# Division of the first weight-group transpose evacuation between the Scalar and Vector engines, with its semaphores

A Trainium2 kernel in raw Bass, reviewed for correctness before it was run.

## The reference

~~~python
import numpy as np
import jax
import jax.numpy as jnp
def _softmax(x, axis=-1):
    return jax.nn.softmax(x, axis=axis)
def _gelu(x):
    return jax.nn.gelu(x, approximate=True)
def _silu(x):
    return jax.nn.silu(x)
def _sigmoid(x):
    return jax.nn.sigmoid(x)
def _layernorm(x, axis=-1, eps=1e-05):
    m = jnp.mean(x, axis=axis, keepdims=True)
    v = jnp.var(x, axis=axis, keepdims=True)
    return (x - m) / jnp.sqrt(v + eps)
def _scatter_add(tgt, idx, src, axis=0):
    return tgt.at[idx].add(src)
def _segment_sum(src, seg, n):
    return jax.ops.segment_sum(src, seg, n)
kernel_name = 'mk_rec_standalone_d1_rec_r8_52ae2d'
def setup_inputs(seed: int=0):
    np.random.seed(seed)
    _w = jnp.asarray
    def _rec_inputs():
        import jax
        import jax.numpy as jnp
        _rk = jax.random.key(seed)
        r_inputs_A = -0.000292821 + 1.00034 * jax.random.normal(jax.random.fold_in(_rk, 1), (512, 32, 64), jnp.float32)
        r_inputs_B = -1.39393e-06 + 0.999914 * jax.random.normal(jax.random.fold_in(_rk, 2), (512, 32, 64), jnp.float32)
        return (r_inputs_A, r_inputs_B)
    r_inputs_A, r_inputs_B = _rec_inputs()
    def _L0_rec_setup():
        import jax, jax.numpy as jnp
        import numpy as np
        BATCH, F, E = (256, 32, 64)
        key = jax.random.key(seed)
        kA, kB, kW = jax.random.split(key, 3)
        inputs_A = jax.random.normal(kA, (BATCH, F, E), dtype=jnp.float32)
        inputs_B = jax.random.normal(kB, (BATCH, F, E), dtype=jnp.float32)
        W = jax.random.normal(kW, (F, E, E), dtype=jnp.float32) * (1.0 / np.sqrt(E))
        return {'inputs_A': inputs_A, 'inputs_B': inputs_B, 'W': W}
    _L0_rec_all = _L0_rec_setup()
    _L0_rec_in = {k: v for k, v in _L0_rec_all.items() if k in ('W',)}
    del _L0_rec_all
    return {'r_inputs_A': r_inputs_A, 'r_inputs_B': r_inputs_B, 'L0_rec_W': _L0_rec_in['W']}
def reference(r_inputs_A, r_inputs_B, L0_rec_W):
    import jax
    import jax.numpy as jnp
    def _L0_rec_ref(inputs_A, inputs_B, W):
        import jax, jax.numpy as jnp
        import numpy as np
        BATCH, F, E = (256, 32, 64)
        proj = jnp.einsum('bfe,fde->bfd', inputs_A, W)
        B_, F_, E_ = inputs_A.shape
        p = proj[:, :, None, :] * inputs_B[:, None, :, :]
        return p.reshape(B_, F_ * F_, E_)
    y = _L0_rec_ref(r_inputs_A, r_inputs_B, L0_rec_W)
    return y
_drawn_inputs = setup_inputs
def setup_inputs(seed=0):
    import zlib
    import numpy as np
    out = dict(_drawn_inputs(seed))
    spreads = {}
    factors = {}
    for name, (base, spread) in spreads.items():
        noise = np.random.default_rng([zlib.crc32(name.encode()), seed]).standard_normal(out[name].shape)
        drawn = base * np.exp(spread * noise) if base else spread * noise
        out[name] = jnp.asarray(drawn.astype(out[name].dtype))
    for name, factor in factors.items():
        out[name] = (out[name] * factor).astype(out[name].dtype)
    return out
~~~

## The kernel before

This version passed the check below.

~~~python
from contextlib import ExitStack
import concourse.bass as bass
from concourse import mybir
F32 = mybir.dt.float32
ALU = mybir.AluOpType
ACT = mybir.ActivationFunctionType
def projected_pairwise_products(nc: bass.Bass, A: bass.AP, B: bass.AP, W: bass.AP, out: bass.AP):
    BATCH, F, E = A.shape
    P = 128
    TILES = BATCH // P
    GF = 512 // E
    GROUPS = F // GF
    CF = 2
    CPG = GF // CF
    CHUNKS = F // CF
    SLOTS = 8
    ROUNDS = CHUNKS // SLOTS
    WR = GF * E // P
    H = P // E
    A_rows = A.rearrange("(t p) f e -> t p (f e)", p=P)
    B_rows = B.rearrange("(t p) f e -> p t (f e)", p=P)
    W_rows = W.rearrange("f d e -> (f d) e").rearrange("(q p r) e -> p q (r e)", p=P, r=WR)
    out_rows = out.rearrange("b r e -> b (r e)")
    CHUNK = CF * F * E
    with ExitStack() as ctx:
        def sb(name, shape):
            return ctx.enter_context(nc.sbuf_tensor(name, shape, F32))
        def sem(name):
            return ctx.enter_context(nc.semaphore(name))
        a_sb = sb("a_sb", [P, F * E])
        b_sb = sb("b_sb", [P, TILES, F * E])
        w_sb = sb("w_sb", [P, GROUPS, WR * E])
        wT = sb("wT", [E, GROUPS, P, WR])
        aT = sb("aT", [E, 2, GF // H, H, P])
        ident = sb("ident", [P, P])
        ring = sb("ring", [P, SLOTS, CHUNK])
        ps_aT = ctx.enter_context(nc.psum_tensor("ps_aT", [P, 2, GF // H, P], F32))
        ps_wT = ctx.enter_context(nc.psum_tensor("ps_wT", [P, 512], F32))
        ps_wT_rows = ps_wT[:, 0:WR // H * P].rearrange("x (m p) -> x m p", p=P)
        ps_proj = ctx.enter_context(nc.psum_tensor("ps_proj", [P, GROUPS, GF * E], F32))
        ident_zeroed = sem("ident_zeroed")
        ident_ready = sem("ident_ready")
        w_first_loaded = sem("w_first_loaded")
        w_rest_loaded = sem("w_rest_loaded")
        a_first_loaded = sem("a_first_loaded")
        a_rest_loaded = sem("a_rest_loaded")
        a_tile_loaded = sem("a_tile_loaded")
        b_first_loaded = sem("b_first_loaded")
        b_rest_loaded = sem("b_rest_loaded")
        wT_in_psum = sem("wT_in_psum")
        wT_copied = sem("wT_copied")
        aT_in_psum = sem("aT_in_psum")
        aT_copied = sem("aT_copied")
        proj_ready = sem("proj_ready")
        products_ready = sem("products_ready")
        stored = [sem(f"stored{s}") for s in range(SLOTS)]
        block = ctx.enter_context(nc.Block())
        @block.gpsimd
        def _(pool):
            nc.gpsimd.memset(ident[:], 0.0).then_inc(ident_zeroed, 1)
            pool.wait_ge(ident_zeroed, 1)
            nc.gpsimd.affine_select(out=ident[:], in_=ident[:], compare_op=ALU.not_equal, fill=1.0, base=0,
                                    pattern=[[-1, P]], channel_multiplier=1).then_inc(ident_ready, 1)
        @block.sync
        def _(sp):
            sp.dma_start(a_sb[:, 0:GF * E], A_rows[0, :, 0:GF * E]).then_inc(a_first_loaded, 16)
            sp.dma_start(b_sb[:, 0, :], B_rows[:, 0, :]).then_inc(b_first_loaded, 16)
            sp.dma_start(w_sb[:, 1:GROUPS, :], W_rows[:, 1:GROUPS, :]).then_inc(w_rest_loaded, 16)
            sp.dma_start(a_sb[:, GF * E:], A_rows[0, :, GF * E:]).then_inc(a_rest_loaded, 16)
            sp.dma_start(b_sb[:, 1:TILES, :], B_rows[:, 1:TILES, :]).then_inc(b_rest_loaded, 16)
            with sp.Fori(0, TILES) as t:
                for c in range(CHUNKS):
                    s = c % SLOTS
                    sp.wait_ge(products_ready, t * CHUNKS + c + 1)
                    sp.dma_start(out_rows[bass.ds(t * P, P), c * CHUNK:(c + 1) * CHUNK],
                                 ring[:, s, :]).then_inc(stored[s], 16)
            for s in range(SLOTS):
                sp.wait_ge(stored[s], 16 * TILES * ROUNDS)
        @block.scalar
        def _(act):
            def copy_aT(n, q, reused):
                act.wait_ge(aT_in_psum, n + 1)
                if reused:
                    act.wait_ge(proj_ready, n - 1)
                for h in range(H):
                    last = nc.scalar.activation(aT[:, q % 2, :, h, :], ps_aT[h * E:(h + 1) * E, q % 2, :, :], ACT.Copy)
                last.then_inc(aT_copied, 1)
            act.dma_start(w_sb[:, 0, :], W_rows[:, 0, :]).then_inc(w_first_loaded, 16)
            for q in range(GROUPS):
                act.wait_ge(wT_in_psum, q + 1)
                for h in range(H):
                    last = nc.scalar.activation(wT[:, q, :, h:WR:H].rearrange("e p m -> e m p"),
                                                ps_wT_rows[h * E:(h + 1) * E, :, :], ACT.Copy)
                last.then_inc(wT_copied, 1)
                copy_aT(q, q, q >= 2)
            with act.Fori(1, TILES) as t:
                act.wait_ge(aT_in_psum, t * GROUPS)
                act.dma_start(a_sb[:], A_rows[bass.ds(t, 1)].rearrange("o p x -> (o p) x")).then_inc(a_tile_loaded, 16)
                for q in range(GROUPS):
                    copy_aT(t * GROUPS + q, q, True)
        @block.tensor
        def _(pe):
            wT_cols = wT[:].rearrange("e q p r -> e (q p r)")
            def turn_W(q):
                if q >= 1:
                    pe.wait_ge(wT_copied, q)
                for m in range(WR // H):
                    last = nc.tensor.transpose(ps_wT_rows[:, m, :], w_sb[:, q, m * P:(m + 1) * P], ident[:])
                last.then_inc(wT_in_psum, 1)
            def turn_A(n, q, reused):
                if reused:
                    pe.wait_ge(aT_copied, n - 1)
                for j in range(GF // H):
                    f = q * GF + j * H
                    last = nc.tensor.transpose(ps_aT[:, q % 2, j, :], a_sb[:, f * E:(f + H) * E], ident[:])
                last.then_inc(aT_in_psum, 1)
            def project(n, q):
                pe.wait_ge(aT_copied, n + 1)
                for j in range(GF):
                    f = q * GF + j
                    last = nc.tensor.matmul(ps_proj[:, q, j * E:(j + 1) * E], aT[:, q % 2, j // H, j % H, :],
                                            wT_cols[:, f * E:(f + 1) * E], start=True, stop=True)
                last.then_inc(proj_ready, 1)
            pe.wait_ge(ident_ready, 1)
            for q in range(GROUPS):
                if q == 0:
                    pe.wait_ge(w_first_loaded, 16)
                if q == 1:
                    pe.wait_ge(w_rest_loaded, 16)
                turn_W(q)
                if q == 0:
                    pe.wait_ge(a_first_loaded, 16)
                if q == 1:
                    pe.wait_ge(a_rest_loaded, 16)
                turn_A(q, q, q >= 2)
                pe.wait_ge(wT_copied, q + 1)
                project(q, q)
            with pe.Fori(1, TILES) as t:
                pe.wait_ge(a_tile_loaded, 16 * t)
                for q in range(GROUPS):
                    turn_A(t * GROUPS + q, q, True)
                    pe.wait_ge(products_ready, (t - 1) * CHUNKS + (q + 1) * CPG)
                    project(t * GROUPS + q, q)
        @block.vector
        def _(dve):
            def multiply(t, c, reused):
                s, q, j = c % SLOTS, c // CPG, c % CPG
                if j == 0:
                    dve.wait_ge(proj_ready, t * GROUPS + q + 1)
                if reused:
                    dve.wait_ge(stored[s], (t * ROUNDS + c // SLOTS) * 16)
                proj = ps_proj[:, q, j * CF * E:(j + 1) * CF * E].rearrange("p (f o e) -> p f o e", f=CF, o=1)
                b = b_sb[:, bass.ds(t, 1), :].rearrange("p o (g e) -> p o g e", g=F)
                nc.vector.tensor_tensor(ring[:, s, :].rearrange("p (f g e) -> p f g e", f=CF, g=F),
                                        proj.to_broadcast([P, CF, F, E]), b.to_broadcast([P, CF, F, E]),
                                        ALU.mult).then_inc(products_ready, 1)
            dve.wait_ge(b_first_loaded, 16)
            for c in range(CHUNKS):
                multiply(0, c, c >= SLOTS)
            dve.wait_ge(b_rest_loaded, 16)
            with dve.Fori(1, TILES) as t:
                for c in range(CHUNKS):
                    multiply(t, c, True)
def kernel(r_inputs_A, r_inputs_B, L0_rec_W):
    import numpy as np
    import concourse.bacc as bacc
    from concourse.bass_utils import run_bass_kernel_spmd
    nc = bacc.Bacc("TRN2", target_bir_lowering=False, num_devices=1)
    arrays, args = {}, []
    for name, a in (("A", r_inputs_A), ("B", r_inputs_B), ("W", L0_rec_W)):
        arrays[name] = np.ascontiguousarray(a)
        args.append(nc.dram_tensor(name, arrays[name].shape, F32, kind="ExternalInput").ap())
    batch, features, width = arrays["A"].shape
    args.append(nc.dram_tensor("products", (batch, features * features, width), F32, kind="ExternalOutput").ap())
    projected_pairwise_products(nc, *args)
    return run_bass_kernel_spmd(nc, [arrays], core_ids=[0]).results[0]["products"]
~~~

## The change

The prologue turns each group of W on the tensor engine and copies it out of PSUM into `wT`. The Scalar engine did all four copies, and also has to evacuate the transposed A groups. The change hands the group 0 copy to the Vector engine, which is idle until the first projection, so the Scalar engine can start on `aT` at once and the first product comes earlier. Groups 1 to 3 stay on the Scalar engine, and `wT_copied` still counts groups in order.

~~~diff
--- before.py
+++ after.py
@@ -86,13 +86,14 @@
                     last = nc.scalar.activation(aT[:, q % 2, :, h, :], ps_aT[h * E:(h + 1) * E, q % 2, :, :], ACT.Copy)
                 last.then_inc(aT_copied, 1)
             act.dma_start(w_sb[:, 0, :], W_rows[:, 0, :]).then_inc(w_first_loaded, 16)
             for q in range(GROUPS):
-                act.wait_ge(wT_in_psum, q + 1)
-                for h in range(H):
-                    last = nc.scalar.activation(wT[:, q, :, h:WR:H].rearrange("e p m -> e m p"),
-                                                ps_wT_rows[h * E:(h + 1) * E, :, :], ACT.Copy)
-                last.then_inc(wT_copied, 1)
+                if q >= 1:
+                    act.wait_ge(wT_in_psum, q + 1)
+                    for h in range(H):
+                        last = nc.scalar.activation(wT[:, q, :, h:WR:H].rearrange("e p m -> e m p"),
+                                                    ps_wT_rows[h * E:(h + 1) * E, :, :], ACT.Copy)
+                    last.then_inc(wT_copied, 1)
                 copy_aT(q, q, q >= 2)
             with act.Fori(1, TILES) as t:
                 act.wait_ge(aT_in_psum, t * GROUPS)
                 act.dma_start(a_sb[:], A_rows[bass.ds(t, 1)].rearrange("o p x -> (o p) x")).then_inc(a_tile_loaded, 16)
@@ -153,8 +154,13 @@
                 b = b_sb[:, bass.ds(t, 1), :].rearrange("p o (g e) -> p o g e", g=F)
                 nc.vector.tensor_tensor(ring[:, s, :].rearrange("p (f g e) -> p f g e", f=CF, g=F),
                                         proj.to_broadcast([P, CF, F, E]), b.to_broadcast([P, CF, F, E]),
                                         ALU.mult).then_inc(products_ready, 1)
+            dve.wait_ge(wT_in_psum, 1)
+            for h in range(H):
+                last = nc.vector.tensor_copy(wT[:, 0, :, h:WR:H].rearrange("e p m -> e m p"),
+                                             ps_wT_rows[h * E:(h + 1) * E, :, :])
+            last.then_inc(wT_copied, 1)
             dve.wait_ge(b_first_loaded, 16)
             for c in range(CHUNKS):
                 multiply(0, c, c >= SLOTS)
             dve.wait_ge(b_rest_loaded, 16)
~~~

## The check

The check is the build for the chip, then a run in the instruction-level simulator with its race detector on. The run must end, and the outputs must be finite and agree with the reference within bounds. The ways it can end:

A. it passes
B. a data race: two accesses to the same memory (SBUF, PSUM or DRAM) that nothing orders, a PSUM bank conflict among them
C. a semaphore race: a wait that different increments can meet, or an increment or clear that is not ordered with a wait and can change what the wait sees
D. deadlock or hang: instructions wait on each other for ever, whether the build finds the cycle, the simulator stops, or the run times out
E. NaN or inf turns up in an output or on the way
F. wrong values: finite, but they differ from the reference by more than the check allows
G. a read of memory that was never written or still holds another tile's data, or an access out of bounds
H. the build refuses the kernel: no space, an operand or instruction that the hardware rules do not allow, or a check of the builder such as low-precision accumulation
I. the chip stops the program with an error

## The review, before the run

The numbers are TILES=4, GROUPS=4, GF=8, CHUNKS=16, CPG=4, SLOTS=8, ROUNDS=2, WR=4, H=2.

**`wT_copied`, now with two producers (highest risk).** DVE adds 1 for group 0, and ACT adds 1 for each of q=1..3. The total is 4, as before.
- PE waits for 1 before `project(0, 0)` and again in `turn_W(1)`. It waits for 2 before `project(1, 1)` and in `turn_W(2)`, and so on up to 4.
- An ACT increment could stand in for the DVE one only if ACT's q=1 copy could finish first. That copy sits behind `act.wait_ge(wT_in_psum, q + 1)`, that is 2.
- PE reaches 2 only by finishing `turn_W(1)`, which begins with `pe.wait_ge(wT_copied, q)` at q=1.
- The chain is DVE inc, PE wait, PE transposes, `wT_in_psum`=2, ACT wait, ACT inc. The two producers are strictly ordered, and each PE wait has one possible set of increments.

**`wT_in_psum`, now with two waiters.** DVE waits for 1 and ACT for 2, 3 and 4. PE cannot raise it to 2 until DVE has passed its wait and finished copying. ACT skipping the wait for 1 loses nothing, since its q=0 pass no longer touches `ps_wT` or `wT`.

**`ps_wT`.** PE writes group 0 and DVE reads it after `dve.wait_ge(wT_in_psum, 1)`. PE overwrites it only after `wT_copied` reaches 1. ACT's first read is of group 1, which is later still. No two engines are in this bank together.

**Neighbouring banks.** `ps_aT` is 2·4·128·4 = 4096 bytes, two banks. `ps_wT` is one and `ps_proj` is four, seven of eight in all. While DVE reads `ps_wT`, PE may write `ps_aT` and ACT may read it under `aT_in_psum`. Those are different banks from DVE's.

**`wT` group 0.** DVE writes it in two copies with the increment on the second. Vector instructions run in FIFO order, the same reliance the ACT version had. The second copy also starts its PSUM input in quadrant 2 where the first started in quadrant 0, so by the Trainium skill's VectorE page it is held until the first has finished. PE's first read is in `project(0, 0)`, after the wait for 1. Reads in later trips follow in PE order.

**Deadlock.** PE's `turn_W(0)` needs only `ident_ready` and `w_first_loaded`, neither of which comes from DVE. DVE copies before its first `proj_ready` wait, so PE can reach `project(0, 0)`. ACT's `copy_aT(0, 0, False)` needs only `aT_in_psum` ≥ 1, which PE posts before it waits for `wT_copied`. ACT then waits for `wT_in_psum` ≥ 2, which needs DVE but not ACT's own later work. No cycle exists.

**Shapes and legality.** The destination is [64, 2, 128] with steps 2 and 4 inside a partition. The source `ps_wT_rows[h * E:(h + 1) * E, :, :]` is [64, 2, 128]. Both are float32. Source partitions start at 0 or 64 and the destination at 0, as in the ACT copy. The copy has a single PSUM input, so the two-SBUF-input hang rule does not apply.

**Uninitialised reads.** WR//H = 2 transposes fill all 128 partitions and the 256 columns read. Over h=0 and h=1 the slices `h:WR:H` write r=0,2 and r=1,3, so group 0 is complete.

**Unchanged and sound.**
- `aT` reuse waits on `proj_ready` ≥ n−1.
- The ring waits for `(t * ROUNDS + c // SLOTS) * 16` on its own slot semaphore; the final wait is 16·4·2 = 128.
- `ps_proj` reuse waits on `products_ready`.
- `a_sb` reload waits on `aT_in_psum` ≥ 4t.

**Numerics.** A float32 `tensor_copy` replaces an ACT Copy of the same values.

The least trusted place is `wT_copied` with producers on two engines. The wait in `turn_W(1)` closes it.

Chances: A 94%, B 1.5%, C 2%, D 0.5%, E 0.2%, F 0.5%, G 0.3%, H 0.8%, I 0.2%.

Forecast: A.

## The result

The version passed the check.

## Which parts matter

Each of these was run through the same check:

- the change without its part at lines 90 to 94 (from `act.wait_ge(wT_in_psum, q + 1)`) of the kernel before: failed with a data race ("PsumBankConflict: PSUM bank conflict (core 0): Activation READ(ps_wT) and the earlier DVE READ(ps_wT) both use PSUM bank 2, partitions 0-31, and nothing orders them: the earlier instruction is DVE instruction #1 and engine Activation is only synchronized with DVE instructions through #0. Two engines may not access one 2048-byte PSUM bank within the same 32-partition quadrant at the same time, reads included and whether or not their bytes overlap (here partitions 0-63 on DVE and 0-63 on Activation): the bank is one single-ported RAM per partition and the ")
- the change without its part at lines 157 to 157 (from `dve.wait_ge(b_first_loaded, 16)`) of the kernel before: deadlocked ("DeadlockException: Deadlock detected! / simulate(): machine quiescent with 19 timeline(s) still parked — deadlock: /   core 0 I-218: parked on SemWait { wait: SyncWait { sync_type: semaphore, id: 109, ant_name: Some("wT_in_psum"), wait_mode: sem_ge_imm, wait_value: Some(2), wait_reg: None }, receive_overhead_ns: 8 }")

## Why

The change moves one PSUM evacuation to another engine. The risks are two engines in one PSUM bank, and a semaphore with two producers.

**The bank of `ps_wT`.** `ps_aT` takes 2·4·128·4 = 4096 bytes per partition, so two banks, and `ps_wT` takes the next. That matches "PSUM bank 2" in the first run. Its accesses in the new version form a chain:
- PE transposes group 0, and `last.then_inc(wT_in_psum, 1)` raises the count to 1.
- DVE passes `dve.wait_ge(wT_in_psum, 1)`, reads both halves and raises `wT_copied` to 1.
- PE passes `pe.wait_ge(wT_copied, q + 1)` with q=0, projects, and only then enters `turn_W(1)`.
- `wT_in_psum` becomes 2, and ACT's first read of the bank follows `act.wait_ge(wT_in_psum, q + 1)` with q=1.

So DVE is finished with this bank before ACT starts on it. The guard `if q >= 1:` is what removes ACT from the group 0 stage.

The run without that part left both engines copying group 0, each after the same value 1. It failed with "Activation READ(ps_wT) and the earlier DVE READ(ps_wT) both use PSUM bank 2, partitions 0-31, and nothing orders them". Two reads were enough. Partitions 0-63 on both sides fit the h=0 slices of both engines, though the message does not name the weight group. That version would also have given `wT_copied` five increments, with two able to meet the first wait. The report stopped at the bank, so that fault was not shown.

**`wT_copied`.** DVE adds 1 for group 0 and ACT adds 1 for each of groups 1 to 3, four in all, which matches the largest wait of 4. Each increment can come only after PE has consumed the one before it, because the next copy needs the next transpose. No wait can be met by the wrong engine's increment.

**Progress.** In the run without the DVE copy, nobody raised `wT_copied` to 1. On ACT, `copy_aT(0, 0, False)` comes first and the q=1 wait for `wT_in_psum` ≥ 2 comes after it. The message shows that value: "wait_value: Some(2)". On PE, the wait for `wT_copied` ≥ 1 before `project(0, 0)` comes first, and `turn_W(1)`, the only source of the second `wT_in_psum` increment, comes later. By the code, ACT waits for PE's later transpose, and PE waits for an increment that only ACT's later copy could now give. The quoted message names only the `wT_in_psum` wait, so PE's place is read from the code.

The passing version breaks this loop because the DVE copy stands ahead of every `proj_ready` wait on DVE. Placed after the first `multiply` loop, it would deadlock by the code: DVE would wait for `proj_ready`, which PE cannot post without `wT_copied`. Not run.

**The content of `wT`.** For h=0 and h=1 the slices `h:WR:H` write r=0,2 and r=1,3, so group 0 is complete. The increment hangs on the second copy. An increment on the first copy would let PE go on with half of the group unsignalled. Not run.

**What is not settled.** The runs show that both parts are needed together. They do not test the semaphore count alone, the choice of copy that carries the increment, or whether the change saves time.

## On a chip

The single increment stands for both DVE copies only if the first has finished when the second completes. The Trainium skill's VectorE page supports this with its model of held instructions, since the second copy reads PSUM from quadrant 2 after the first read from quadrant 0, but it says no vendor document describes that model. Nothing shown comes from a run on a chip, and no timing is given.

## The review in hindsight

The forecast was right. The deciding step was the chain "DVE inc, PE wait, PE transposes, `wT_in_psum`=2, ACT wait, ACT inc", which orders the two readers of `ps_wT` and the two producers of `wT_copied` at once. The run with ACT's group 0 copy put back failed on exactly the bank that the review cleared with "ACT's first read is of group 1, which is later still".

The deadlock paragraph also holds. The run without the DVE copy stopped with a waiter on `wT_in_psum` at 2, the wait that the review said "needs DVE".

One addition: the review's argument ends with "The wait in `turn_W(1)` closes it." In PE's order, `pe.wait_ge(wT_copied, q + 1)` before `project(0, 0)` already demands the value 1, so the wait in `turn_W(1)` asks for nothing new. The review lists both waits, and the conclusion is the same.

## What to carry to other kernels

When work on a PSUM bank moves from one engine to another, check that the old engine's access is gone or ordered against the new one: two engines merely reading one bank and quadrant without an order can fail, as a run here did. When a semaphore gains a second producer, write out the chain from each increment to the next and show that no later one can arrive early. Then check that the moved work stands in its new engine's stream ahead of any wait that depends on it; with the moved copy missing, the run here deadlocked.
